# A change to a kernel

A Trainium2 kernel in raw Bass. Each change is traced through the code before it is run; then its result is given, and at the end why.

## The inputs

From the reference program:

~~~python
kernel_name = 'mk_decoder_postln_d2_seqx_r4_9d2732'
~~~

The reference program's inputs, by name, type and shape:

~~~text
x: float32 [4, 512, 256]
ctx_512: float32 [4, 1601, 128]
L0_attn_in_proj_weight: float32 [768, 256]
L0_attn_in_proj_bias: float32 [768]
L0_attn_out_proj_weight: float32 [256, 256]
L0_attn_out_proj_bias: float32 [256]
L0_xattn_Wq: float32 [256, 256]
L0_xattn_bq: float32 [256]
L0_xattn_Wk: float32 [128, 256]
L0_xattn_bk: float32 [256]
L0_xattn_Wv: float32 [128, 256]
L0_xattn_bv: float32 [256]
L0_ffn_w_router: float32 [16, 256]
L0_ffn_gate_up_proj: float32 [16, 256, 1024]
L0_ffn_down_proj: float32 [16, 512, 256]
L0_ffn_w_gate: float32 [512, 256]
L0_ffn_w_up: float32 [512, 256]
L0_ffn_w_down: float32 [256, 512]
L1_attn_wq_w: float32 [256, 256]
L1_attn_wq_b: float32 [256]
L1_attn_wk_w: float32 [256, 256]
L1_attn_wk_b: float32 [256]
L1_attn_wv_w: float32 [256, 256]
L1_attn_wv_b: float32 [256]
L1_attn_wo_w: float32 [256, 256]
L1_attn_wo_b: float32 [256]
L1_xattn_Wq: float32 [256, 256]
L1_xattn_bq: float32 [256]
L1_xattn_Wk: float32 [128, 256]
L1_xattn_bk: float32 [256]
L1_xattn_Wv: float32 [128, 256]
L1_xattn_bv: float32 [256]
L1_xattn_Wo: float32 [256, 256]
L1_xattn_bo: float32 [256]
L1_ffn_Wq: float32 [256, 256]
L1_ffn_routers: float32 [255, 256]
L1_ffn_leaf_keys: float32 [256, 256]
L1_ffn_leaf_values: float32 [256, 256]
L1_ffn_Wout_w: float32 [256, 256]
L1_ffn_Wout_b: float32 [256]
~~~

## The kernel

This version passes the check below. Parts that the changes do not touch are left out, as marked.

~~~python
from contextlib import ExitStack
import numpy as np
import concourse.bass as bass
from concourse import mybir
F32 = mybir.dt.float32
BF16 = mybir.dt.bfloat16
I32 = mybir.dt.int32
ALU = mybir.AluOpType
ACT = mybir.ActivationFunctionType
AX = mybir.AxisListType.X
P = 128
B, L, D = 4, 512, 256
N = B * L
T = N // P
TB = L // P
KD = D // P
# ... lines 17 to 21 left out
BANK = 512
# ... lines 23 to 25 left out
GROUPS = B * H // G
# ... lines 27 to 37 left out
ETILES = (N - E) // P + E
CHUNKS = T // 2
PAIR_TILES = lambda c: [2 * c, 2 * c + 1]
# ... lines 41 to 44 left out
class Tail:
    def __init__(self, env, c, name, banks, tiles, kc, behind=0, inputs=True, copied=False, slots=None, scaled=False):
        self.env, self.tiles, self.kc, self.banks, self.behind = env, tiles, kc, banks, behind
        self.tc = tc = len(tiles(0))
        self.ring = ring = TB // tc
        self.slots = slots or (ring, ring, ring)
        self.shared = banks[0] == banks[2]
        sb, sem = env.alloc(c)
# ... lines 53 to 59 left out
        self.s_nm = sem(name + "_nm") if scaled else None
        self.s_cT_ps = sem(name + "_cT_ps")
        self.s_cT = sem(name + "_cT")
        self.s_proj = sem(name + "_proj")
        self.s_pr = sem(name + "_pr") if copied else None
        self.s_xb = sem(name + "_xb")
# ... lines 66 to 71 left out
        self.s_xT_ps = sem(name + "_xT_ps")
# ... lines 73 to 75 left out
        at = self.banks[which] * BANK + c % self.slots[which] * width
        return self.env.PS[:, at:at + width]
    def free(self, engine, sem, c, ring=None):
# ... lines 79 to 81 left out
    def pool_residual(self, pool, c, add):
        x = self.env.x
        for t in self.tiles(c):
            last = pool.tensor_tensor(x[:, t, :], x[:, t, :], add(t), ALU.add)
        last.then_inc(self.s_xb, 1)
# ... lines 87 to 91 left out
    def pe_in(self, pe, c, nat, ready):
        self.free(pe, self.s_cT, c, self.slots[0])
        if self.shared and c > self.behind:
            pe.wait_ge(self.s_xT, c - self.behind)
        for i in range(self.tc):
            ready(i)
            last = self.turn(pe, self.ps(0, c), i, nat(i))
        last.then_inc(self.s_cT_ps, 1)
    def act_in(self, act, c):
        act.wait_ge(self.s_cT_ps, c + 1)
        self.free(act, self.s_proj, c)
        act.activation(self.cT[:, c % self.ring, :, :].rearrange("p k n -> p (k n)"), self.ps(0, c),
                       ACT.Copy).then_inc(self.s_cT, 1)
    def pe_proj(self, pe, c, w, lhs=None):
        if lhs is None:
            pe.wait_ge(self.s_cT, c + 1)
# ... lines 108 to 114 left out
    def act_proj(self, act, c):
        act.wait_ge(self.s_proj, c + 1)
        self.free(act, self.s_xn, c)
        act.activation(self.r[:, c % self.ring, :, :].rearrange("p t n -> p (t n)"), self.ps(1, c),
                       ACT.Copy).then_inc(self.s_pr, 1)
# ... lines 120 to 122 left out
    def dve_add(self, dve, c):
        dve.wait_ge(self.s_pr, c + 1)
        dve.wait_ge(self.s_xb, c + 1)
        r = self.r[:, c % self.ring, :, :]
        dve.tensor_tensor(r, r, self.x_chunk(c), ALU.add).then_inc(self.s_r, 1)
    def dve_sum(self, dve, c, biased=True):
        dve.wait_ge(self.s_proj, c + 1)
        if biased:
            dve.wait_ge(self.s_xb, c + 1)
        self.free(dve, self.s_xn, c)
        dve.tensor_tensor(self.r[:, c % self.ring, :, :], self.ps(1, c).rearrange("p (t n) -> p t n", t=self.tc),
                          self.x_chunk(c), ALU.add).then_inc(self.s_r, 1)
    def dve_stats(self, dve, c, ready=None):
# ... lines 136 to 144 left out
        dve.tensor_scalar(self.ve[:, u, :], self.mv[:, u, :, 1], EPS, None, ALU.add).then_inc(self.s_ve, 1)
# ... lines 146 to 171 left out
    def pe_out(self, pe, c):
# ... lines 173 to 176 left out
        last.then_inc(self.s_xT_ps, 1)
    def act_out(self, act, c):
        act.wait_ge(self.s_xT_ps, c + 1)
# ... lines 180 to 196 left out
class Split:
    def __init__(self, env, c, name, width, bias, dst, slots, ring, rope=None, width_of=None):
        self.env, self.width, self.bias, self.dst, self.rope, self.ring = env, width, bias, dst, rope, ring
        self.width_of = width_of or (lambda n: width)
        self.slots = slots
        self.per = lambda n: sum(len(slot_runs(run)) for run in slots(n))
        sb, sem = env.alloc(c)
# ... lines 204 to 220 left out
    def act_hi(self, act, n, ps):
# ... lines 222 to 224 left out
        if self.rope:
            act.wait_ge(self.s_whole, n + 1)
            act.activation(self.parts[:, u, 0, 0:self.width_of(n)], self.whole[:, u, :], ACT.Copy).then_inc(self.s_hi, 1)
# ... lines 228 to 230 left out
    def act_mid(self, act, n):
        act.wait_ge(self.s_rest, n + 1)
        act.activation(self.parts[:, n % self.ring, 1, 0:self.width_of(n)], self.rest[:, n % self.ring, 0:self.width_of(n)], ACT.Copy).then_inc(self.s_mid, 1)
    def dve_rot(self, dve, n, full, ps_a, ps_b):
# ... lines 235 to 240 left out
        dve.scalar_tensor_tensor(self.tb[:, u, :], ps_b, bb, self.rope(n)[1], ALU.add, ALU.mult).then_inc(self.s_rot, 1)
    def dve_rest(self, dve, n, ps=None):
# ... lines 243 to 249 left out
        else:
            dve.scalar_tensor_tensor(self.rest[:, u, 0:self.width_of(n)], ps, self.bias(n), self.parts[:, u, 0, 0:self.width_of(n)],
                                     ALU.add, ALU.subtract).then_inc(self.s_rest, 1)
    def pool_whole(self, pool, n):
# ... lines 254 to 257 left out
        pool.tensor_tensor(self.whole[:, u, :], self.ta[:, n % 2, :], self.tb[:, n % 2, :], ALU.add).then_inc(self.s_whole, 1)
# ... lines 259 to 279 left out
        self.env = env
        sb, sem = env.alloc(c)
# ... lines 282 to 307 left out
class KeyParts:
    def __init__(self, env, c):
        self.env = env
        sb, sem = env.alloc(c)
# ... lines 312 to 325 left out
    def act_hi(self, act, n):
# ... lines 327 to 330 left out
        act.activation(self.parts[:, u, 0, 0:w_], self.whole[:, u, 0:w_], ACT.Copy).then_inc(self.s_hi, 1)
# ... lines 332 to 338 left out
    def act_mid(self, act, n):
        u, w_ = n % 2, WholeKeys.width(n)
        act.wait_ge(self.s_rest, n + 1)
        act.activation(self.parts[:, u, 1, 0:w_], self.rest[:, u, 0:w_], ACT.Copy).then_inc(self.s_mid, 1)
# ... lines 343 to 355 left out
class Values:
    def __init__(self, env, c, name, items, dst):
        self.env, self.items, self.dst = env, items, dst
        sb, sem = env.alloc(c)
# ... lines 360 to 367 left out
        for n, (b, kts, rows) in enumerate(items):
# ... lines 369 to 375 left out
    def act_copy(self, act, n, ps):
# ... lines 377 to 384 left out
        act.activation(out, ps[0:rows, 0:k * D].rearrange("p (h d) -> p h d", d=HD), ACT.Copy).then_inc(self.s_v, 1)
    def sp_out(self, sp, n):
        b, kts, rows = self.items[n]
        sp.wait_ge(self.s_v, n + 1)
        for i, kt in enumerate(kts):
# ... lines 390 to 394 left out
def l0_attn(nc, env):
    w, PS = env.w, env.PS
    W3 = 3 * D
    tiles = lambda c: [s * TB + c for s in range(B)]
    PAIRS = 4 * TB
    vitems = [(b, kts, ctx_rows(kts[-1])) for b in range(B) for kts in ((0, 1, 2, 3), (4, 5, 6, 7), (8, 9, 10, 11), (12,))]
# ... lines 401 to 406 stand in the diff
        keys = WholeKeys(env, c_)
        val = Values(env, c_, "xv", vitems, env.vx)
        qkv = sb("qkv", [P, 2, B, W3], F32)
# ... lines 410 to 416 left out
        cx = sb("cx", [P, 2, B, D], F32)
        zt = sb("zt", [P, D], F32)
        ones3 = sb("ones3", [3, P], BF16)
        bparts = sb("bparts", [3, W3], BF16)
        brow = sb("brow", [3, 2, W3], F32)
        bpart = sb("bpart", [3, 2, W3], BF16)
        s_const = sem("ld_const")
        s_xT = [sem(f"ld_xT{c}") for c in range(TB)]
        s_x = sem("ld_x")
# ... lines 426 to 433 left out
        s_qkv = sem("a0_qkv")
# ... lines 435 to 437 left out
        s_cx = sem("a0_cx")
        s_used = sem("a0_used")
        s_bkb = sem("c0_bkb")
        s_wps = sem("c0_wps")
# ... lines 442 to 446 left out
        with nc.Block() as block:
            @block.sync
            def _(sp):
# ... lines 450 to 455 left out
                for b in range(B):
                    sp.dma_start(env.ctxT[:, b * CTX:(b + 1) * CTX], env.d["ctxT"][:, b * CTX:(b + 1) * CTX]).then_inc(s_c[b], 16)
                    if b == 0:
                        sp.dma_start(env.x[:, :, :], env.d["x"].rearrange("(t p) n -> p t n", p=P)).then_inc(s_x, 16)
# ... lines 460 to 466 left out
                sp.wait_ge(s_zd, 16 * -(-ETILES // ZR))
            @block.tensor
# ... lines 469 to 483 stand in the diff
                                      start=(k == 0), stop=False)
# ... lines 485 to 491 stand in the diff
                    b, m = divmod(p // 2, KD)
                    if p % (2 * KD) == 0:
                        pe.wait_ge(s_c[b], 16)
                    if p >= 1:
                        pe.wait_ge(keys.s_k, p)
                    k0, k1 = WholeKeys.cut(p)
                    for q in range(k0, k1, BANK):
                        e = min(q + BANK, k1)
                        last = pe.matmul(K_PS[:, q - k0:e - k0], w["x_wk"][:, m * P:(m + 1) * P],
                                         env.ctxT[:, b * CTX + q:b * CTX + e], start=True, stop=True)
                    last.then_inc(keys.s_full, 1)
                    vb, kts, rows = vitems[p]
                    pe.wait_ge(s_c[vb], 16)
                    if p >= 1:
                        pe.wait_ge(val.s_v, p)
                    for j, kt in enumerate(kts):
                        last = pe.matmul(V_PS[0:rows, j * D:(j + 1) * D],
                                         env.ctxT[:, vb * CTX + kt * P:vb * CTX + kt * P + rows], w["x_wv"],
                                         start=True, stop=True)
                    last.then_inc(val.s_full, 1)
# ... lines 512 to 516 left out
                def into(c):
                    tail.pe_in(pe, c, lambda i: cx[:, c % 2, i, :], lambda i: pe.wait_ge(s_cx, c + 1))
                def output(c, read):
                    pe.wait_ge(s_qkv, read)
                    tail.pe_proj(pe, c, lambda k: w["a0_out"][:, k, :])
                def matrices():
# ... lines 523 to 531 left out
                    last.then_inc(s_wps, 1)
# ... lines 533 to 538 left out
                    last.then_inc(s_cps, 1)
                for c in range(TB):
# ... lines 541 to 562 stand in the diff
                tail.pe_out(pe, TB - 1)
            @block.scalar
            def _(act):
                for n, (dst, src) in enumerate(env.loads["a"]):
# ... lines 567 to 570 left out
                act.activation(env.cb[:, :], env.cf[:, 0:P], ACT.Copy)
                def read(c, s):
                    act.wait_ge(s_ps, c * B + s + 1)
# ... lines 574 to 580 stand in the diff
                        act.wait_ge(s_wa, 16 * (len(env.loads["a"]) - 2))
                    keys.act_copy(act, p, K_PS[:, 0:WholeKeys.width(p)], w["x_bk"][:, p // 2 % KD:p // 2 % KD + 1])
                    val.act_copy(act, p, V_PS)
                for s in range(B):
                    read(0, s)
                for c in range(TB):
# ... lines 587 to 593 stand in the diff
                        read(c + 1, 1)
                    if c >= 1:
                        tail.act_proj(act, c - 1)
                    act.wait_ge(s_sh, c + 1)
# ... lines 598 to 612 stand in the diff
                act.activation(env.wf[:, :], W_PS[:, 0:KD * CD + 1], ACT.Copy)
                tail.act_out(act, TB - 1)
            @block.gpsimd
            def _(pool):
                pool.memset(zt[:, :], 0.0).then_inc(s_zt, 1)
# ... lines 618 to 629 stand in the diff
                        tail.pool_rstd(pool, c - 1)
                tail.pool_rstd(pool, TB - 1)
            @block.vector
            def _(dve):
# ... lines 634 to 638 left out
                def attend(c):
                    v5 = qkv[:, c % 2, :, :].rearrange("p s (h n) -> p s h n", n=3 * HD)
                    dve.wait_ge(s_qkv, B * (c + 1))
                    for s in range(B):
                        pr = prod[:, s % 2, :, :].rearrange("p t (h d) -> p t h d", d=HD)
                        link(dve.tensor_tensor(pr, v5[:, s, :, 0:HD].unsqueeze(1).to_broadcast([P, B, H, HD]),
                                               v5[:, :, :, HD:2 * HD], ALU.mult))
                        last = dve.tensor_reduce(sc[:, s, :, :].rearrange("p t h -> p (t h)"),
                                                 prod[:, s % 2, :, :].rearrange("p t (h d) -> p (t h) d", d=HD), AX, ALU.add)
                    link(last)
                    link(dve.tensor_reduce(mx[:, :, :], sc[:, :, :, :].rearrange("p s t h -> p s h t"), AX, ALU.max))
                    dve.tensor_tensor(sc[:, :, :, :], sc[:, :, :, :],
                                      mx[:, :, :].unsqueeze(2).to_broadcast([P, B, B, H]),
# ... lines 652 to 656 left out
                    link(dve.tensor_reduce(sm[:, :, :], ex[:, :, :, :].rearrange("p s t h -> p s h t"), AX, ALU.add))
                    link(dve.reciprocal(rs[:, :, :], sm[:, :, :]))
                    link(dve.tensor_tensor(ex[:, :, :, :], ex[:, :, :, :],
                                           rs[:, :, :].unsqueeze(2).to_broadcast([P, B, B, H]), ALU.mult))
                    if c >= 2:
                        dve.wait_ge(tail.s_cT_ps, c - 1)
                    for s in range(B):
                        pr = prod[:, s % 2, :, :].rearrange("p t (h d) -> p t h d", d=HD)
                        m = dve.tensor_tensor(pr, ex[:, s, :, :].unsqueeze(3).to_broadcast([P, B, H, HD]),
# ... lines 666 to 671 left out
                        link(dve.tensor_tensor(half[:, :, :], prod[:, s % 2, 0:2, :], prod[:, s % 2, 2:4, :], ALU.add))
                        last = dve.tensor_tensor(cx[:, c % 2, s, :], half[:, 0, :], half[:, 1, :], ALU.add)
                    last.then_inc(s_cx, 1)
# ... lines 675 to 684 left out
                dve.scalar_tensor_tensor(bparts[:, :], brow[:, 1, :], env.ident[0:3, 2:3], brow[:, 0, :],
                                         ALU.mult, ALU.add).then_inc(s_bp, 1)
# ... lines 687 to 689 left out
                dve.tensor_copy(bkb[:, :, :], w["c0_bk"].unsqueeze(2).to_broadcast([P, KD, P])).then_inc(s_bkb, 1)
# ... lines 691 to 694 left out
def l0_xattn(nc, env):
    w, PS = env.w, env.PS
# ... lines 697 to 700 left out
    env.logits = M_PS[:, P:P + T * E]
    with ExitStack() as c_:
        sb, sem = env.alloc(c_)
# ... lines 704 to 710 left out
        cx = sb("cx0", [P, T], F32)
# ... lines 712 to 740 left out
        s_xb = sem("c0_xb")
# ... lines 742 to 748 left out
        env.s_fw = sem("f_w")
        ROUNDS = ((0, 8), (8, CT))
        SPLIT = BANK // P
        bank = lambda n: PS[:, n * BANK:(n + 1) * BANK]
        with nc.Block() as block:
# ... lines 754 to 854 left out
            def _(act):
# ... lines 856 to 872 left out
                for t in range(T + 3):
                    if 1 <= t <= T:
                        turned(t - 1, 0)
                    if t >= 3:
                        act.wait_ge(s_xps, t - 2)
                        act.activation(env.xT[:, :, (t - 3) * P:(t - 2) * P],
                                       O_PS[:, D:2 * D].rearrange("p (k n) -> p k n", k=KD), ACT.Copy).then_inc(s_xT, 1)
# ... lines 880 to 892 left out
                    if 1 <= t <= T:
                        act.wait_ge(s_zps, t)
                        act.activation(zT[:, (t - 1) % 2, :], M_PS[:, 0:P], ACT.Copy).then_inc(s_z, 1)
            @block.gpsimd
            def _(pool):
# ... lines 898 to 900 left out
                last.then_inc(s_xb, 1)
# ... lines 902 to 907 left out
            def _(dve):
# ... lines 909 to 925 left out
                def norm(t):
                    dve.wait_ge(s_pr, t + 1)
                    link(dve.reciprocal(rinv[:, t:t + 1], rsum[:, t:t + 1]))
                    if t == 0:
                        dve.wait_ge(s_xb, 1)
                    dve.wait_ge(s_ops, t + 1)
                    dve.scalar_tensor_tensor(r[:, t % 2, :], O_PS[:, 0:D], rinv[:, t:t + 1], env.x[:, t, :],
                                             ALU.mult, ALU.add).then_inc(s_r, 1)
# ... lines 934 to 936 left out
                    dve.tensor_scalar(ve[:, :], mv[:, 1:2], EPS, None, ALU.add).then_inc(s_ve, 1)
# ... lines 938 to 944 left out
                dve.tensor_scalar(cq[:, :], cx[:, :], crow[:, D:D + 1], None, ALU.add).then_inc(s_cq, 1)
# ... lines 946 to 955 left out
def l0_ffn(nc, env, hb):
    w, PS = env.w, env.PS
    R = 3
    with ExitStack() as c_:
        sb, sem = env.alloc(c_)
# ... lines 961 to 981 left out
        LAST = ETILES - 1
# ... lines 983 to 1014 left out
        with ExitStack() as c2:
# ... lines 1016 to 1054 left out
            with nc.Block() as block:
# ... lines 1056 to 1138 left out
                def _(act):
                    def turn(j, u):
# ... lines 1141 to 1143 left out
                        act.activation(xtT[:, u, :, :].rearrange("p k n -> p (k n)"), T_PS[:, 0:D], ACT.Copy).then_inc(s_t, 1)
# ... lines 1145 to 1250 left out
def combine_and_prepare(nc, env, hT, xs, slot, hb):
    w, PS = env.w, env.PS
# ... lines 1253 to 1259 left out
    with ExitStack() as c_:
        _, sem = env.alloc(c_)
# ... lines 1262 to 1264 left out
        s_ga = [sem(f"f_ga{c}", keep=True) for c in range(CHUNKS)]
# ... lines 1266 to 1275 left out
        pair = lambda item: PS[:, (4 + 2 * (item % 2)) * BANK:(6 + 2 * (item % 2)) * BANK]
# ... lines 1277 to 1285 left out
        with nc.Block() as block:
# ... lines 1287 to 1347 left out
            def _(dve):
                for c in range(STEPS):
                    if c < CHUNKS:
# ... lines 1351 to 1354 left out
                        dve.tensor_tensor(tail.r[:, u, :, :], tail.r[:, u, :, :], xs[:, 2 * c:2 * c + 2, :],
                                          ALU.add).then_inc(s_all, 1)
# ... lines 1357 to 1388 left out
    def __init__(self, env, c, name, NK, causal, qp, kp, vp, Q=None):
# ... lines 1390 to 1392 left out
        sb, _ = env.alloc(c)
# ... lines 1394 to 1396 left out
        sb, sem = env.alloc(c)
# ... lines 1398 to 1433 left out
        self.env, self.tail, self.split = env, tail, split
# ... lines 1435 to 1437 left out
        env, (b, m) = self.env, divmod(n, KD)
# ... lines 1439 to 1459 left out
def heads_loop(nc, env, name, hb, OT, keys=None, queries=None):
    PS = env.PS
# ... lines 1462 to 1481 left out
    rest_after = {(1, BEHIND + 1 + 2 * i): n for i, n in enumerate(keys.rest)} if causal else {}
    LATER = range(2 * KD, B * KD)
    project_at = {3 + 2 * (KD * i + k): (n, k) for i, n in enumerate(LATER) for k in range(KD)}
    split_after = {10 + 4 * i: n for i, n in enumerate(LATER)}
# ... lines 1486 to 1489 left out
    def at(g, n):
        return g * U + n + (max(g - 1, 0) + (n > BEHIND and g > 0))
# ... lines 1492 to 1499 left out
    with ExitStack() as c:
        sb, sem = env.alloc(c)
# ... lines 1502 to 1515 left out
        s_1 = sem(name + "_1")
        s_1free = sem(name + "_1free")
# ... lines 1518 to 1523 stand in the diff
        s_exp = sem(name + "_exp")
        s_pv = sem(name + "_pv")
        s_ot = sem(name + "_ot")
        S_PS = lambda p: PS[:, p % 2 * 2 * BANK:(p % 2 + 1) * 2 * BANK].rearrange("p (j n) -> p j n", j=2)
        bank = lambda place: PS[:, (4 + place % R1) * BANK:(5 + place % R1) * BANK]
        M_PS = lambda g: bank(shift_at(g))[0:2 * COLS, 0:P]
        O_PS = PS[:, 7 * BANK:8 * BANK]
        with nc.Block() as block:
# ... lines 1532 to 1569 left out
            def _(pool):
# ... lines 1571 to 1592 left out
                def parts(g):
# ... lines 1594 to 1596 left out
                    pool.tensor_copy(mh[:, :, 0, :], by(g)).then_inc(s_step, 1)
# ... lines 1598 to 1603 stand in the diff
                        parts(g)
                    return
# ... lines 1606 to 1617 left out
            def _(pe):
                def bank_free(place):
                    if place >= R1 and place - R1 in by_scalar:
                        pe.wait_ge(s_mrow, by_scalar[place - R1] + 1)
                    elif place >= R1:
                        pe.wait_ge(s_1free, reduced(place - R1))
                def unit(g, u, n, first):
# ... lines 1625 to 1628 left out
                    tile, to, out = base(h), place(h, 0), bank(at(g, n))
                    if qt is None:
# ... lines 1631 to 1714 left out
            def _(act):
                def output(g):
                    act.wait_ge(s_pv, g * KT + (PR + KT))
                    act.activation(OT[:, g:g + 1, :].rearrange("p g n -> p (g n)"), O_PS, ACT.Copy).then_inc(s_ot, 1)
# ... lines 1719 to 1732 left out
                def row(g):
                    act.wait_ge(s_1, shift_at(g) + 1)
                    act.activation(mrow[:, :], M_PS(g), ACT.Copy).then_inc(s_mrow, 1)
# ... lines 1736 to 1756 left out
            def _(dve):
                def unit(g, n):
# ... lines 1759 to 1762 left out
                    if qt is None:
                        dve.tensor_reduce(part[:, g % 2, col:col + TB, e], src[:, 0:TB * LEFT].rearrange("p (t k) -> p t k", t=TB),
                                          AX, ALU.max).then_inc(s_1free, 1)
                    elif causal:
                        k1 = (qt + 1) * P
                        dve.tensor_tensor_reduce(src[:, 0:k1], src[:, 0:k1], env.later[:, L - k1:L], 1.0, -3e38,
                                                 ALU.add, ALU.max, mx[:, g % 2, col + qt:col + qt + 1]).then_inc(s_1free, 1)
# ... lines 1770 to 1800 left out
                if causal:
                    high(GROUPS - 1)
                    low(GROUPS - 1)
# ... lines 1804 to 1812 stand in the diff
        sb, sem = env.alloc(c_)
        tail = Tail(env, c_, name, (2, 4, 2), PAIR_TILES, KD, behind=3)
        if queries:
            sp_ = Split(env, c_, "xq", L, lambda n: w["x_bq"][:, n % KD:n % KD + 1],
                        lambda n: [a.rearrange("(n p s) l -> n p s l", p=P, s=PROD)[n] for a in env.qx], lambda n: Q_PARTS, 4)
            later = LaterQueries(env, tail, sp_)
            hb.semaphores(sem, "xa")
            s_wd = sem("l1_wd")
            s_ones = sem("l1_ones")
# ... lines 1822 to 1832 stand in the diff
        with nc.Block() as block:
            @block.tensor
            def _(pe):
                def by_query(t):
                    b, i = divmod(t, TB)
                    if t >= 2:
                        pe.wait_ge(s_cx, t - 1)
                    for g in range(G):
                        last = pe.transpose(PS[:, (t % 2) * BANK + g * P:(t % 2) * BANK + (g + 1) * P],
                                            OT[:, b * G + g, i * P:(i + 1) * P], env.ident)
                    last.then_inc(s_ops, 1)
                def query_block(n):
# ... lines 1845 to 1856 stand in the diff
                            by_query(t)
                    for n in blocks_at(c):
                        query_block(n)
                    if 3 <= c < CHUNKS + 3:
                        pe.wait_ge(tail.s_cT, min(c, CHUNKS))
                        tail.pe_out(pe, c - 3)
                    if 1 <= c <= CHUNKS:
                        tail.pe_proj(pe, c - 1, lambda k: wo[:, k, :])
                    if c < CHUNKS:
                        tail.pe_in(pe, c, lambda i: cx[:, (2 * c + i) % 4, :], lambda i: pe.wait_ge(s_cx, 2 * c + i + 1))
            @block.scalar
            def _(act):
                for c in range(STEPS):
                    for n in blocks_at(c):
                        sp_.act_hi(act, n, Q_PS(n))
                    if 3 <= c < CHUNKS + 3:
                        tail.act_out(act, c - 3)
                    if c < CHUNKS:
                        tail.act_in(act, c)
# ... lines 1876 to 1878 left out
            def _(pool):
                pool.wait_ge(s_bias, 1)
                for c in range(STEPS):
                    if c < CHUNKS:
                        tail.pool_residual(pool, c, lambda t: bo)
                    if queries and c < 2 * hb.RING:
                        pool.wait_ge(tail.s_xb, c + 1)
                        hb.ones_tile(pool, c // 2, c % 2).then_inc(s_ones, 1)
                        pool.wait_ge(s_ones, c + 1)
                    if 1 <= c <= CHUNKS:
# ... lines 1889 to 1892 left out
            def _(dve):
                def context(t):
                    if t >= 4:
                        dve.wait_ge(tail.s_cT_ps, t // 2 - 1)
                    o = PS[:, (t % 2) * BANK:(t % 2 + 1) * BANK].rearrange("p (h n) -> p h n", n=VW)
                    dve.wait_ge(s_ops, t + 1)
                    dve.reciprocal(rc[:, t % 2, :], o[:, :, HD:HD + 1].rearrange("p h n -> p (h n)")).then_inc(s_rc, 1)
# ... lines 1900 to 1908 stand in the diff
                            context(t)
                    if 2 <= c < CHUNKS + 2:
                        tail.dve_apply(dve, c - 2)
                    if 1 <= c <= CHUNKS:
                        tail.dve_sum(dve, c - 1)
# ... lines 1914 to 1916 left out
            if queries:
                @block.sync
                def _(sp):
# ... lines 1920 to 1930 left out
                    for n in range(KD, 2 * KD):
# ... lines 1932 to 1938 stand in the diff
    DEPTH = 8
    OUT, GATES, LEAVES, TREE, LAST = 2, 3, 4, 5, 6
# ... lines 1941 to 1970 stand in the diff
        with nc.Block() as block:
            @block.tensor
            def _(pe):
                def by_query(t):
                    b, i = divmod(t, TB)
                    if t >= 2:
                        pe.wait_ge(s_cx, t - 1)
                    for g in range(G):
                        last = pe.transpose(O_PS(t)[:, g * P:(g + 1) * P], OT[:, b * G + g, i * P:(i + 1) * P], env.ident)
                    last.then_inc(s_ops, 1)
# ... lines 1981 to 1987 stand in the diff
                        for k in range(KD):
# ... lines 1989 to 2006 stand in the diff
                        tree.pe_in(pe, c, lambda i: leaf[:, c % 2, i, :], lambda i: pe.wait_ge(s_leaf, c + 1))
                    if s == 1:
                        for n, (a, b_, width) in enumerate((("d_wq", "d_rT", NG), ("d_lvT", "d_woT", D))):
# ... lines 2010 to 2013 left out
                                                     start=(k == 0), stop=(k == KD - 1))
# ... lines 2015 to 2023 stand in the diff
                def gates(c):
# ... lines 2025 to 2028 left out
                    for e, sign in enumerate((-1.0, 1.0)):
# ... lines 2030 to 2035 stand in the diff
                        tree.act_in(act, s - TREE)
                    if at(s, GATES) is not None:
                        gates(s - GATES)
                    if s == 1:
# ... lines 2040 to 2065 stand in the diff
            def _(dve):
                steps = [0]
# ... lines 2068 to 2071 left out
                def context(t):
                    if t >= 4:
                        dve.wait_ge(proj.s_cT_ps, t // 2 - 1)
                    o = O_PS(t).rearrange("p (h n) -> p h n", n=VW)
                    dve.wait_ge(s_ops, t + 1)
                    dve.reciprocal(rc[:, t % 2, :], o[:, :, HD:HD + 1].rearrange("p h n -> p (h n)")).then_inc(s_rc, 1)
                    dve.wait_ge(s_rc, t + 1)
                    dve.tensor_tensor(cx[:, t % 4, :].rearrange("p (h d) -> p h d", d=HD), o[:, :, 0:HD],
                                      rc[:, t % 2, :].unsqueeze(2).to_broadcast([P, H, HD]), ALU.mult).then_inc(s_cx, 1)
                def leaves(c):
                    dve.wait_ge(s_og, c + 1)
                    if c >= 2:
                        dve.wait_ge(tree.s_cT_ps, c - 1)
                    above = og[:, c % 2, :, 0, :]
                    for level in range(1, DEPTH):
                        n = 1 << level
                        dst = leaf[:, c % 2, :, :] if level == DEPTH - 1 else lp[:, level % 2, :, 0:2 * n]
                        last = dve.tensor_tensor(dst.rearrange("p t (n e) -> p t n e", e=2),
                                                 above.unsqueeze(3).to_broadcast([P, 2, n, 2]),
                                                 og[:, c % 2, :, n - 1:2 * n - 1, :], ALU.mult)
                        above = dst
# ... lines 2093 to 2114 stand in the diff
            @block.sync
            def _(sp):
                for c in range(CHUNKS):
                    ts = PAIR_TILES(c)
                    sp.wait_ge(tree.s_xn, c + 1)
                    sp.dma_start(env.d["out"][ts[0] * P:(ts[-1] + 1) * P, :].rearrange("(t p) n -> p t n", p=P),
                                 env.x[:, ts[0]:ts[-1] + 1, :]).then_inc(s_out, 16)
                sp.wait_ge(s_out, 16 * CHUNKS)
CF = 3 * P + 2 * E + ETILES + 4 * L
CF_FIRST = 3 * P + 2 * E + ETILES
MATS = {
# ... lines 2126 to 2128 left out
    "s_wq": (D, D, "1"), "s_wk": (D, D, "1"), "s_wv": (D, D, "1"), "s_wo": (D, D, "1"),
    "x_wq": (D, D, "1"), "x_wo": (D, D, "1"),
    "d_wq": (D, D, "d"), "d_rT": (D, D - 1, "d"), "d_lvT": (D, D, "d"), "d_woT": (D, D, "d"),
}
ROWS = {"a0_bout": "a", "c0_bv": "c", "s_bo": "1", "x_bo": "1", "d_bout": "d"}
COLS = {"x_bk": "a", "c0_bq": "c", "c0_bk": "c", "s_bq": "1", "s_bk": "1", "x_bq": "1", "s_bv": "1", "x_bv": "1"}
def build(nc, d):
    env = Env()
    env.d = d
    with ExitStack() as ctx:
        layer_sems = []
        def alloc(c):
            def sb(name, shape, dt):
                return c.enter_context(nc.sbuf_tensor(name, shape, dt))
            def sem(name, keep=False):
                handle = nc.alloc_semaphore(name)
                if not keep:
                    layer_sems.append(handle)
                return handle
            return sb, sem
        def next_layer():
            with nc.Block() as block:
                @block.sync
                def _(sp):
                    numbers = sorted(handle.num for handle in layer_sems)
                    first = numbers[0]
                    for n, number in enumerate(numbers):
# ... lines 2156 to 2161 left out
        env.alloc, env.next_layer = alloc, next_layer
        sb, sem = alloc(ctx)
        scratch = lambda name, shape, dt: nc.dram_tensor(name, shape, dt, kind="Internal").ap()
        env.kw = scratch("kw", (B * D, CTX), F32)
        env.kx = scratch("kx", (B * D, 3, CTX), BF16)
        env.qx = scratch("qx", (2, B * H * HALF, L), BF16)
        env.vx = scratch("vx", (GROUPS, CTX, G * VW), F32)
        env.ks = scratch("ks", (B * D * len(SLOTS["k"]), L), BF16)
        env.qs = scratch("qs", (B * D * len(SLOTS["q"]), L), BF16)
        env.vs = scratch("vs", (GROUPS, L, G * VW), F32)
        env.xg = scratch("xg", (ETILES * P, D), F32)
        env.yg = scratch("yg", (ETILES * P, D), F32)
        env.xg_t = env.xg.rearrange("(j p) n -> j p n", p=P)
        env.yg_t = env.yg.rearrange("(j p) n -> j p n", p=P)
        env.gu_t, env.dn_t = d["f_gu"], d["f_dn"]
        psum = ctx.enter_context(nc.psum_tensor("psum", [P, 8 * BANK], F32))
        env.PS = psum[:, :]
        env.x = sb("x_sb", [P, T, D], F32)
        env.xT = sb("xT_sb", [P, KD, N], F32)
        env.cf = sb("cf_sb", [P, CF], F32)
        env.cb = sb("cb_sb", [P, P], BF16)
        mh = sb("mhalf", [P, TB], F32)
        env.mhalf = mh[:, :]
        at = 0
# ... lines 2186 to 2189 left out
        env.ident, env.tri, env.ones, env.iota16, env.thr16, env.iota32, env.cos, env.sin, env.sin_neg, env.later = parts
        env.identb = env.cb[:, :]
        env.w, env.loads = {}, {"a": [], "c": [], "f": [], "1": [], "d": []}
# ... lines 2193 to 2239 left out
        def slots(a, name):
            rows = a.rearrange("(g h r) l -> g r h l", g=GROUPS, h=G)
            return lambda g, half: rows[g][HD * FIRST_SLOT[name][half]:HD * FIRST_SLOT[name][half] + HALF]
        sa = HeadBuffers(env, ctx, "sa", L, True, slots(env.qs, "q"), slots(env.ks, "k"), env.vs)
        later_keys = l0_ffn(nc, env, sa)
        weights("d", ctx, big)
        with ExitStack() as c1:
            sb1, _ = alloc(c1)
            OT = sb1("OT", [P, GROUPS, L], F32)
# ... lines 2249 to 2257 stand in the diff
    at = 0
    def put(a):
# ... lines 2260 to 2262 left out
    put(np.eye(P, dtype=np.float32))
# ... lines 2264 to 2276 left out
def kernel(**inputs):
# ... lines 2278 to 2284 left out
    arrays = {
# ... lines 2286 to 2295 left out
        "s_bv": cols(a["L1_attn_wv_b"]), "s_wo": c(a["L1_attn_wo_w"]), "s_bo": c(a["L1_attn_wo_b"]),
        "x_wq": c(a["L1_xattn_Wq"]), "x_bq": cols(a["L1_xattn_bq"]), "x_wk": c(a["L1_xattn_Wk"]),
        "x_bk": cols(a["L1_xattn_bk"]), "x_wv": c(a["L1_xattn_Wv"]), "x_bv": cols(a["L1_xattn_bv"]),
        "x_wo": c(a["L1_xattn_Wo"]), "x_bo": c(a["L1_xattn_bo"]),
# ... lines 2300 to 2310 left out
~~~

## The check

Each version is built for the chip and then run in the instruction-level simulator with its race detector on. The run must end, and the outputs must be finite and agree with the reference within bounds. A version can fail by a data race, a semaphore race, a deadlock, NaN or inf, wrong values, a read of memory that it has not written, or a refusal by the build. The simulator fills memory that was never written with NaN and refuses most reads of bytes that still belong to an earlier tile. The race detector takes semaphore waits and drains, with what follows from them, as order. Queue order serves between TensorE's matmuls and transposes, except in the row-tile case below; on another engine it does not order a compute instruction's write after an earlier compute instruction's read, whatever the distance. It also counts as data races, when nothing orders them, two engines on one PSUM bank and 32-partition quadrant, reads included; two matmuls from different row tiles of one tiling mode into one bank and quadrant; and two Pool instructions in which different Q7 cores both read or both write the same 16 partitions, the cores being counted from each operand's start partition. A wait on an engine's compute instruction covers its earlier compute instructions. Most reads of SBUF or PSUM bytes last written under another tensor's name are refused, padding included.

## Change 1, to the kernel above

~~~diff
--- before.py
+++ after.py
@@ -401,6 +401,8 @@
     assert PAIRS == len(vitems) == WholeKeys.PIECES
     V_PS = PS[:, 4 * BANK:6 * BANK]
     K_PS = PS[:, 6 * BANK:8 * BANK]
+    Q_BANK = lambda c, s: 4 if c == 0 and s % 2 else 0
+    PAIRS_AFTER = (((0,), (), (1,), ()), ((2,), (3,), (), (4,)), ((5,), (6,), (7,), (8,)), ((9,), (10, 11), (12, 13), (14, 15)))
     with ExitStack() as c_:
         sb, sem = env.alloc(c_)
         tail = Tail(env, c_, "t0", (2, 0, 2), tiles, KD, copied=True)
@@ -469,15 +471,18 @@
             def _(pe):
                 def project(c, s):
                     n = c * B + s
-                    if n >= 1:
+                    if c >= 1:
                         pe.wait_ge(s_qkv, n)
+                    elif n >= 2:
+                        pe.wait_ge(s_qkv, n - 1)
                     if s == 0:
                         pe.wait_ge(s_xT[c], 16 * KD)
                     if s == 2 and c >= 2:
                         pe.wait_ge(tail.s_pr, c - 1)
                     t = s * TB + c
+                    bank = lambda e: (Q_BANK(c, s) + e) * BANK
                     for e in range(2):
-                        o = PS[:, e * BANK:e * BANK + W3 // 2]
+                        o = PS[:, bank(e):bank(e) + W3 // 2]
                         cols = slice(e * W3 // 2, (e + 1) * W3 // 2)
                         for k in range(KD):
                             pe.matmul(o, env.xT[:, k, t * P:(t + 1) * P], w["a0_in"][:, k, cols],
@@ -485,7 +490,7 @@
                     if n == 0:
                         pe.wait_ge(s_bp, 1)
                     for e in range(2):
-                        last = pe.matmul(PS[:, e * BANK:e * BANK + W3 // 2], ones3[:, :],
+                        last = pe.matmul(PS[:, bank(e):bank(e) + W3 // 2], ones3[:, :],
                                          bparts[:, e * W3 // 2:(e + 1) * W3 // 2], start=False, stop=True)
                     last.then_inc(s_ps, 1)
                 def pair(p):
@@ -541,22 +546,26 @@
                     ahead = c + 1 < TB
                     if ahead:
                         project(c + 1, 0)
-                    pair(4 * c)
+                    for p in PAIRS_AFTER[c][0]:
+                        pair(p)
                     if c >= 1:
                         into(c - 1)
                     if ahead:
                         project(c + 1, 1)
                     if c >= 1:
                         output(c - 1, B * (c + 1) + 2 if ahead else B * TB)
-                    pair(4 * c + 1)
+                    for p in PAIRS_AFTER[c][1]:
+                        pair(p)
                     if ahead:
                         project(c + 1, 2)
-                    pair(4 * c + 2)
+                    for p in PAIRS_AFTER[c][2]:
+                        pair(p)
                     if c >= 1:
                         tail.pe_out(pe, c - 1)
                     if ahead:
                         project(c + 1, 3)
-                    pair(4 * c + 3)
+                    for p in PAIRS_AFTER[c][3]:
+                        pair(p)
                 into(TB - 1)
                 output(TB - 1, B * TB)
                 matrices()
@@ -574,7 +583,7 @@
                     if c >= 2 and s == 0:
                         act.wait_ge(s_used, c - 1)
                     act.activation(qkv[:, c % 2, s, :].rearrange("p (e n) -> p e n", e=2),
-                                   PS[:, 0:2 * BANK].rearrange("p (e n) -> p e n", e=2)[:, :, 0:W3 // 2],
+                                   PS[:, Q_BANK(c, s) * BANK:(Q_BANK(c, s) + 2) * BANK].rearrange("p (e n) -> p e n", e=2)[:, :, 0:W3 // 2],
                                    ACT.Copy).then_inc(s_qkv, 1)
                 def pair(p):
                     if p == 0:
@@ -587,7 +596,8 @@
                     ahead = c + 1 < TB
                     if ahead:
                         read(c + 1, 0)
-                    pair(4 * c)
+                    for p in PAIRS_AFTER[c][0]:
+                        pair(p)
                     if c >= 1:
                         tail.act_in(act, c - 1)
                     if ahead:
@@ -598,15 +608,18 @@
                     act.activation(ex[:, :, :, :].rearrange("p a b h -> p (a b h)"),
                                    sc[:, :, :, :].rearrange("p a b h -> p (a b h)"), ACT.Exp,
                                    scale=SCALE).then_inc(s_ex, 1)
-                    pair(4 * c + 1)
+                    for p in PAIRS_AFTER[c][1]:
+                        pair(p)
                     if ahead:
                         read(c + 1, 2)
-                    pair(4 * c + 2)
+                    for p in PAIRS_AFTER[c][2]:
+                        pair(p)
                     if c >= 1:
                         tail.act_out(act, c - 1)
                     if ahead:
                         read(c + 1, 3)
-                    pair(4 * c + 3)
+                    for p in PAIRS_AFTER[c][3]:
+                        pair(p)
                 tail.act_in(act, TB - 1)
                 tail.act_proj(act, TB - 1)
                 act.wait_ge(s_wps, 1)
@@ -618,12 +631,12 @@
                 pool.memset(env.mhalf, -0.5)
                 val.pool_init(pool)
                 pool.wait_ge(s_zt, 1)
+                pool.wait_ge(s_x, 16)
                 for i in range(0, ETILES, ZR):
                     n = min(ZR, ETILES - i)
                     pool.dma_start(env.xg[i * P:(i + n) * P, :].rearrange("(a p) n -> p a n", p=P),
                                    zt[:, :].unsqueeze(1).to_broadcast([P, n, D])).then_inc(s_zd, 16)
                 pool.wait_ge(s_wa, 16 * (len(env.loads["a"]) - 2))
-                pool.wait_ge(s_x, 16)
                 for c in range(TB):
                     tail.pool_residual(pool, c, lambda t: w["a0_bout"])
                     if c >= 1:
@@ -1518,6 +1531,7 @@
         if not causal:
             s_cuts = sem(name + "_cuts")
             s_mrow = sem(name + "_mrow")
+            s_xb = sem(name + "_xb")
         s_step = sem(name + "_step")
         s_mh = sem(name + "_mh")
         s_2 = sem(name + "_2")
@@ -1598,6 +1612,10 @@
                     pool.wait_ge(s_step, g + 1)
                     pool.tensor_tensor(mh[:, :, 1, :], by(g), mh[:, :, 0, :], ALU.subtract).then_inc(s_mh, 1)
                 if not causal:
+                    for t in range(T):
+                        last = pool.tensor_tensor(env.x[:, t, :], env.x[:, t, :], env.w["x_bo"], ALU.add)
+                    last.then_inc(s_xb, 1)
+                    pool.wait_ge(s_xb, 1)
                     for g in range(GROUPS):
                         if 2 <= g <= GROUPS - R + 1:
                             reload_v(g - 2, (g - 2) % R)
@@ -1804,9 +1822,10 @@
                     shift(GROUPS - 1)
                 else:
                     of_cuts(GROUPS - 1)
-def heads_tail(nc, env, name, OT, wo, bo, bv, hb=None):
+def heads_tail(nc, env, name, OT, here, later_, hb=None):
     w, PS = env.w, env.PS
     queries = hb is not None
+    wo, bo = w[here + "_wo"], w[here + "_bo"]
     STEPS = CHUNKS + 3
     blocks_at = lambda c: range((c - 5) // 2 * KD, (c - 3) // 2 * KD) if queries and c in (5, 7) else ()
     with ExitStack() as c_:
@@ -1822,11 +1841,11 @@
         Q_PS = lambda n: PS[:, (6 + n % 2) * BANK:(7 + n % 2) * BANK]
         rc = sb(name + "_rc", [P, 2, H], F32)
         cx = sb(name + "_cx", [P, 4, D], F32)
-        bvb = sb(name + "_bvb", [P, KD, P], F32)
+        bvb = sb(name + "_bvb", [P, 2, KD, P], F32)
         s_bvb = sem(name + "_bvb")
         s_bps = sem(name + "_bps")
         s_bias = sem(name + "_bias")
-        B_PS = PS[:, 7 * BANK:7 * BANK + D]
+        B_PS = lambda n: PS[:, 7 * BANK + n * D:7 * BANK + (n + 1) * D]
         s_ops = sem(name + "_ops")
         s_rc = sem(name + "_rc")
         s_cx = sem(name + "_cx")
@@ -1845,12 +1864,13 @@
                     if n >= 2:
                         sp_.freed(pe, n - 2)
                     else:
-                        pe.wait_ge(s_bias, 1)
+                        pe.wait_ge(s_bias, 2)
                     later.project(pe, n, Q_PS(n))
-                pe.wait_ge(s_bvb, 1)
-                for k in range(KD):
-                    last = pe.matmul(B_PS, bvb[:, k, :], wo[:, k, :], start=(k == 0), stop=(k == KD - 1))
-                last.then_inc(s_bps, 1)
+                for n, of in enumerate((here, later_)):
+                    pe.wait_ge(s_bvb, n + 1)
+                    for k in range(KD):
+                        last = pe.matmul(B_PS(n), bvb[:, n, k, :], w[of + "_wo"][:, k, :], start=(k == 0), stop=(k == KD - 1))
+                    last.then_inc(s_bps, 1)
                 for c in range(STEPS):
                     if c < CHUNKS:
                         for t in PAIR_TILES(c):
@@ -1900,9 +1920,11 @@
                     dve.wait_ge(s_rc, t + 1)
                     dve.tensor_tensor(cx[:, t % 4, :].rearrange("p (h d) -> p h d", d=HD), o[:, :, 0:HD],
                                       rc[:, t % 2, :].unsqueeze(2).to_broadcast([P, H, HD]), ALU.mult).then_inc(s_cx, 1)
-                dve.tensor_copy(bvb[:, :, :], bv.unsqueeze(2).to_broadcast([P, KD, P])).then_inc(s_bvb, 1)
-                dve.wait_ge(s_bps, 1)
-                dve.tensor_tensor(bo, B_PS, bo, ALU.add).then_inc(s_bias, 1)
+                for n, of in enumerate((here, later_)):
+                    dve.tensor_copy(bvb[:, n, :, :], w[of + "_bv"].unsqueeze(2).to_broadcast([P, KD, P])).then_inc(s_bvb, 1)
+                dve.wait_ge(s_bps, 2)
+                for n, of in enumerate((here, later_)):
+                    dve.tensor_tensor(w[of + "_bo"], B_PS(n), w[of + "_bo"], ALU.add).then_inc(s_bias, 1)
                 for c in range(STEPS):
                     if c < CHUNKS:
                         for t in PAIR_TILES(c):
@@ -1932,7 +1954,7 @@
                         sp_.sp_out(sp, n)
                     sp.wait_ge(s_wd, 16 * len(env.loads["d"]))
     return later if queries else None
-def l1_out(nc, env, OT, wo, bo, bv):
+def l1_out(nc, env, OT, wo):
     w, PS = env.w, env.PS
     M = D
     NG = M - 1
@@ -1941,30 +1963,26 @@
     STEPS = CHUNKS + LAST + 1
     with ExitStack() as c_:
         sb, sem = env.alloc(c_)
-        proj = Tail(env, c_, "t4", (2, 4, 2), PAIR_TILES, KD, behind=1, slots=(2, 1, 2), scaled=True)
+        proj = Tail(env, c_, "t4", (2, 4, 2), PAIR_TILES, KD, behind=3, slots=(2, 1, 2), scaled=True)
         tree = Tail(env, c_, "t5", (6, 7, 5), PAIR_TILES, KD, slots=(1, 1, 1), scaled=True)
         rc = sb("t4_rc", [P, 2, H], F32)
         cx = sb("t4_cx", [P, 4, D], F32)
-        bvb = sb("t4_bvb", [P, KD, P], F32)
         wr = sb("wr", [P, KD, M], F32)
         lw = sb("lw", [P, KD, D], F32)
         og = sb("og", [P, 2, 2, M, 2], F32)
         lp = sb("lp", [P, 2, 2, M // 2], F32)
         leaf = sb("leaf", [P, 2, 2, M], F32)
-        s_bvb = sem("t4_bvb")
-        s_bps = sem("t4_bps")
-        s_bias = sem("t4_bias")
         s_ops = sem("t4_ops")
         s_rc = sem("t4_rc")
         s_cx = sem("t4_cx")
         s_wps = sem("d_wps")
         s_w = sem("d_w")
+        s_lw = sem("d_lw")
         s_gps = sem("d_gps")
         s_og = sem("d_og")
         s_dve = sem("d_dve")
         s_leaf = sem("d_leaf")
         s_out = sem("d_out")
-        B_PS = PS[:, 7 * BANK:7 * BANK + D]
         O_PS = lambda t: PS[:, t % 2 * BANK:(t % 2 + 1) * BANK]
         G_PS = PS[:, 5 * BANK:6 * BANK]
         at = lambda s, behind: s - behind if 0 <= s - behind < CHUNKS else None
@@ -1981,7 +1999,7 @@
                 def gates(c):
                     pe.wait_ge(proj.s_xT, c + 1)
                     if c == 0:
-                        pe.wait_ge(s_w, 2)
+                        pe.wait_ge(s_w, 1)
                     else:
                         pe.wait_ge(s_og, c)
                     for i, t in enumerate(PAIR_TILES(c)):
@@ -1989,18 +2007,18 @@
                             last = pe.matmul(G_PS[:, i * M:i * M + NG], env.xT[:, k, t * P:(t + 1) * P], wr[:, k, 0:NG],
                                              start=(k == 0), stop=(k == KD - 1))
                     last.then_inc(s_gps, 1)
-                pe.wait_ge(s_bvb, 1)
-                for k in range(KD):
-                    last = pe.matmul(B_PS, bvb[:, k, :], wo[:, k, :], start=(k == 0), stop=(k == KD - 1))
-                last.then_inc(s_bps, 1)
+                for t in PAIR_TILES(0):
+                    by_query(t)
                 for s in range(STEPS):
+                    if s < CHUNKS:
+                        proj.pe_in(pe, s, lambda i: cx[:, (2 * s + i) % 4, :], lambda i: pe.wait_ge(s_cx, 2 * s + i + 1))
                     if at(s, 1) is not None:
                         proj.pe_proj(pe, s - 1, lambda k: wo[:, k, :])
-                    if s < CHUNKS:
-                        for t in PAIR_TILES(s):
+                    if s + 1 < CHUNKS:
+                        for t in PAIR_TILES(s + 1):
                             by_query(t)
                     if at(s, OUT) is not None:
-                        pe.wait_ge(proj.s_cT, s - OUT + 1)
+                        pe.wait_ge(proj.s_cT, min(s + 1, CHUNKS))
                         proj.pe_out(pe, s - OUT)
                     if at(s, TREE) is not None:
                         c = s - TREE
@@ -2015,9 +2033,9 @@
                             last.then_inc(s_wps, 1)
                     if at(s, GATES) is not None:
                         gates(s - GATES)
-                    if s < CHUNKS:
-                        proj.pe_in(pe, s, lambda i: cx[:, (2 * s + i) % 4, :], lambda i: pe.wait_ge(s_cx, 2 * s + i + 1))
                     if at(s, LAST) is not None:
+                        if s == LAST:
+                            pe.wait_ge(s_lw, 1)
                         tree.pe_proj(pe, s - LAST, lambda k: lw[:, k, :])
             @block.scalar
             def _(act):
@@ -2030,6 +2048,8 @@
                         last = act.activation(og[:, c % 2, :, 0:NG, e], logits, ACT.Sigmoid, scale=sign)
                     last.then_inc(s_og, 1)
                 for s in range(STEPS):
+                    if s < CHUNKS:
+                        proj.act_in(act, s)
                     if at(s, OUT) is not None:
                         proj.act_out(act, s - OUT)
                     if at(s, TREE) is not None:
@@ -2040,26 +2060,15 @@
                         act.wait_ge(s_wps, 1)
                         act.activation(wr[:, :, 0:NG], PS[:, 5 * BANK:6 * BANK].rearrange("p (k n) -> p k n", k=KD)[:, :, 0:NG],
                                        ACT.Copy).then_inc(s_w, 1)
-                        act.wait_ge(s_wps, 2)
-                        act.activation(lw[:, :, :], PS[:, 6 * BANK:7 * BANK].rearrange("p (k n) -> p k n", k=KD),
-                                       ACT.Copy).then_inc(s_w, 1)
-                    if s < CHUNKS:
-                        proj.act_in(act, s)
                     if at(s, 1) is not None:
                         proj.act_apply(act, s - 1)
                     if at(s, LAST + 1) is not None:
                         tree.act_apply(act, s - LAST - 1)
             @block.gpsimd
             def _(pool):
-                pool.wait_ge(s_bias, 1)
                 for s in range(STEPS):
                     if at(s, 1) is not None:
                         proj.pool_rstd(pool, s - 1)
-                    if s < CHUNKS:
-                        proj.pool_residual(pool, s, lambda t: bo)
-                    if at(s, OUT + 1) is not None:
-                        pool.wait_ge(proj.s_xT_ps, s - OUT)
-                        tree.pool_residual(pool, s - OUT - 1, lambda t: w["d_bout"])
                     if at(s, LAST) is not None:
                         tree.pool_rstd(pool, s - LAST)
             @block.vector
@@ -2093,22 +2102,25 @@
                         if level < DEPTH - 1:
                             link(last)
                     last.then_inc(s_leaf, 1)
-                dve.tensor_copy(bvb[:, :, :], bv.unsqueeze(2).to_broadcast([P, KD, P])).then_inc(s_bvb, 1)
-                dve.wait_ge(s_bps, 1)
-                dve.tensor_tensor(bo, B_PS, bo, ALU.add).then_inc(s_bias, 1)
+                for t in PAIR_TILES(0):
+                    context(t)
                 for s in range(STEPS):
                     if at(s, 1) is not None:
-                        proj.dve_sum(dve, s - 1)
+                        proj.dve_sum(dve, s - 1, biased=False)
                         proj.dve_stats(dve, s - 1)
-                    if s < CHUNKS:
-                        for t in PAIR_TILES(s):
+                    if s + 1 < CHUNKS:
+                        for t in PAIR_TILES(s + 1):
                             context(t)
+                    if s == 1:
+                        dve.wait_ge(s_wps, 2)
+                        dve.tensor_tensor(lw[:, :, :], PS[:, 6 * BANK:7 * BANK].rearrange("p (k n) -> p k n", k=KD),
+                                          w["d_bout"].unsqueeze(1).to_broadcast([P, KD, D]), ALU.add).then_inc(s_lw, 1)
                     if at(s, 1) is not None:
                         proj.dve_offset(dve, s - 1)
                     if at(s, LEAVES) is not None:
                         leaves(s - LEAVES)
                     if at(s, LAST) is not None:
-                        tree.dve_sum(dve, s - LAST)
+                        tree.dve_sum(dve, s - LAST, biased=False)
                         tree.dve_stats(dve, s - LAST)
                     if at(s, LAST + 1) is not None:
                         tree.dve_offset(dve, s - LAST - 1)
@@ -2249,9 +2261,9 @@
             heads_loop(nc, env, "sa", sa, OT, keys=later_keys)
             with ExitStack() as c2:
                 xa = HeadBuffers(env, c2, "xa", CTX, False, stacks(env.qx), kx_part, env.vx, Q=sa.Q)
-                later = heads_tail(nc, env, "t3", OT, env.w["s_wo"], env.w["s_bo"], env.w["s_bv"], xa)
+                later = heads_tail(nc, env, "t3", OT, "s", "x", xa)
                 heads_loop(nc, env, "xa", xa, OT, queries=later)
-            l1_out(nc, env, OT, env.w["x_wo"], env.w["x_bo"], env.w["x_bv"])
+            l1_out(nc, env, OT, env.w["x_wo"])
 def constants():
     f = np.zeros((P, CF), np.float32)
     i = np.arange(P)
~~~

### Trace

1. The hunks, in the diff's order.
 - l0_attn: `Q_BANK` puts the c=0 odd-s projections in banks 4-5; `PAIRS_AFTER` respreads the 16 pairs.
 - `project`: new `s_qkv` waits and `bank(e)`.
 - PE and ACT loops walk `PAIRS_AFTER`; ACT `read` uses `Q_BANK`.
 - Pool: the `s_x` wait moves ahead of the zeroing DMAs.
 - heads_loop: `s_xb`, and for xa a Pool add of `x_bo` into `env.x`.
 - heads_tail: both bias products, `bvb` [P,2,KD,P], `B_PS(n)` in bank 7, `s_bias` to 2.
 - l1_out: bias work dropped, `proj` behind=3, PE/ACT/DVE steps reordered, `lw` on DVE with `d_bout`, new `s_lw`, both `dve_sum` with biased=False.
 - build: call arguments.

2. Q banks. project(0,0) writes banks 0-1 and project(0,1) banks 4-5, with no `s_qkv` wait. project(0,2), n=2, waits `s_qkv`>=1, so read(0,0) has left banks 0-1. project(0,3) waits >=2, so read(0,1) has left banks 4-5. project(1,0), n=4, waits >=4, all reads done. Could V_PS (banks 4-5) be written by pair(0) under a read? pair(0) follows project(1,0) on PE, behind that wait of 4. ACT's slice `Q_BANK*BANK:(Q_BANK+2)*BANK` matches the PE's address. `V_PS` matmuls use start=True, so earlier bits there do not matter.

3. For c>=1 `project` waits `s_qkv`>=n as before. The tail's projection has tc=4 and fills banks 0-1; `output(c-1, B*(c+1)+2)` waits for read(c+1,1), and project(c+1,2) waits `s_pr`>=c. These lines are untouched.

4. Pairs. Flattened, the tuple is 0,1 | 2,3,4 | 5..8 | 9..15: sixteen in order, and both engines use the same positions. PE at c=0: project(1,0), pair 0, project(1,1), project(1,2), pair 1, project(1,3). ACT: read(1,0), pair 0, read(1,1), exp, read(1,2), pair 1, read(1,3). Does pair 11 hang on `keys.s_k`>=11? ACT copies pair 10 at the same position, before anything that depends on PE's later work. Last trip: 9, into(2), output(2), 10-11, 12-13, pe_out(2), 14-15; ACT: 9, act_in(2), act_proj(2), exp, 10-11, 12-13, act_out(2), 14-15. The orders agree. Contexts arrive by `s_c[p//4]`, from SP DMAs that wait on none of this in the printed lines. After pair 15, output(3) needs act_in(3), which is behind ACT's pair 15, so `matrices` stays behind it.

5. Pool's `s_x` wait: the x DMA is issued by SP after ctx 0, and SP waits `s_zd` only at its end. No cycle.

6. heads_tail. DVE copies bvb[:,0] (`s_bvb` 1) and bvb[:,1] (2); PE waits 1, then 2, writing bank 7 columns 0-255 and 256-511. Does the second group's start harm the first? The first group is finished, and the Trainium skill's PSUM page says `first_mm` clears bits and not data. DVE reads only after `s_bps`>=2, so no collision. It then adds into `s_bo` (`s_bias` 1) and `x_bo` (2). Pool waits 1 and reads only `s_bo`, which the first add finished. Bank 7 is reused as Q_PS(1) after `s_bias`>=2. One PSUM input per add is legal. `x_bv`, `x_wo` and `x_bo` are in load group "1" with `s_wo` and `s_bv`; the wait on that group is left out, so nothing is concluded from it beyond the shared group. bvb grows 1 KiB per partition and l1_out's leaves.

7. xa loop. Pool adds the corrected `x_bo` to sixteen separate x slices, each once, in place, both operands SBUF, start partition 0. It comes in a block after heads_tail's, whose tail wrote x. Does anyone else in this block read x? The queries are projected from `env.xT`, and no printed line of the block names `env.x`. `s_xb` is waited on after its inc. "xa_xb" is a name no printed line repeats. `if not causal` covers both allocation and use.

8. l1_out, banks 2-3. pe_in(s) and pe_out(s-2) share bank 2+s%2. pe_in(s) meets pe_out(s-4), copied when `s_xT`>=s-3: behind=3 gives exactly c-3 (s=4 waits 1; s=7 waits 4). pe_out(s-3), issued in between, uses the other bank. pe_out(s-2) in the same step must not overwrite pe_in(s): `min(s+1, CHUNKS)` on `s_cT` covers it (s=2 waits 3; s=8 waits 8). At s=8 pe_out(6) follows pe_out(4) in bank 2, and gates(4) at step 7 waited `s_xT`>=5.

9. Progress in l1_out. DVE makes contexts 0,1 first; PE by_query 0,1 first. Step 0: pe_in(0) waits `s_cx` 2, by_query(2,3) wait 1 and 2; DVE context 2,3. Step 1: pe_in(1) waits `s_cx` 4, ACT act_in(1), pe_proj(0), by_query(4,5), then the weight products; DVE sums chunk 0, context(4) waits `s_cT_ps`>=1, then lw waits `s_wps` 2. Middle s=5: pe_in(5) needs DVE step 4, which needs leaves(0) only after its contexts; pe_out(3) needs act_apply(3), ACT step 4. Last steps: by_query stops at s=6, pe_in at 7, tree.pe_proj runs at s=6..13. No wait points to a later step of its own chain.

10. Does lw lose its protection now that gates wait `s_w`>=1? Gates use only wr and bank 5, both released by ACT's single inc. Bank 6 is next written by tree.pe_in(0) at s=5, behind `s_leaf`>=1; leaves(0) is on DVE at step 4, after the lw read at step 1, and a wait on an engine's compute instruction covers its earlier compute instructions. The PE reads lw at s=6 after `s_lw`. `d_bout` is a row broadcast over [P,KD,D], one PSUM and one SBUF input: legal.

11. Values. Adding `d_bout` to every lw row adds it times the sum of leaves. og holds sigmoid(x) and sigmoid(-x), and the eight levels multiply to 256 leaves summing to 1, so the bias appears once. The x_bo bias is in x from the xa loop once; both pool_residual calls are gone.

12. biased=False drops `s_xb`. Is tree.dve_sum's read of x still ordered after proj.act_apply? tree.s_proj(c) comes from PE, which earlier issued gates(c), waiting `proj.s_xT`>=c+1, the copy of the pe_out that transposed that x. pe_out's own waits are left out, yet it reads the same x. proj.dve_sum reads x across the block boundary from Pool's add.

13. No step followed a fault to an end. The riskiest access is tree.pe_in(0) rewriting bank 6 after DVE's lw read, closed by `pe.wait_ge(s_leaf, c + 1)`; next is behind=3, closed by step 8. The remaining doubt is the left-out semaphore and space accounting and the load wait for group "1". A pass is expected.

Verdict before the run: it passes the check (chance of passing: 85 in 100).

### Result

The version passed the check. It also gave the right result on a Trainium2 chip.

## Why change 1 passed

A near version failed with a data race:

~~~text
PsumBankConflict: PSUM bank conflict (core 0): DVE READ(psum) and the earlier PE WRITE(psum) both use PSUM bank 7, partitions 0-31, and nothing orders them: the earlier instruction is PE instruction #2806 and engine DVE is only synchronized with PE instructions through #2804.
Prior Instruction I-9179 :  PE Matmult out=[dt.float32@psum_set+3840:[[4096, 128], [1, 256]]] in=[dt.float32@x_wo_sb_set+256:[[512, 128], [1, 256]], dt.float32@t3_bvb_set+384:[[512, 128], [1, 128]]] start_tensor_calc=False stop_tensor_calc=True tile_size=(128, 128) tile_position=(0, 0)  update:S[t3_bps]++1
[cut]
~~~

From that version to this one:

~~~diff
--- before.py
+++ after.py
@@ -1923,6 +1923,6 @@
                 for n, of in enumerate((here, later_)):
                     dve.tensor_copy(bvb[:, n, :, :], w[of + "_bv"].unsqueeze(2).to_broadcast([P, KD, P])).then_inc(s_bvb, 1)
+                dve.wait_ge(s_bps, 2)
                 for n, of in enumerate((here, later_)):
-                    dve.wait_ge(s_bps, n + 1)
                     dve.tensor_tensor(w[of + "_bo"], B_PS(n), w[of + "_bo"], ALU.add).then_inc(s_bias, 1)
                 for c in range(STEPS):
~~~

The tightest place is the bias work in `heads_tail`. `B_PS(0)` and `B_PS(1)` are columns 0-255 and 256-511 of the same bank 7. The columns are disjoint, but the check counts two engines on one bank and 32-partition quadrant as a race, reads included. The PSUM page says the same of the chip: disjoint columns of one bank still collide.

The line that keeps it right is `dve.wait_ge(s_bps, 2)`, placed before both adds. Each PE group increments `s_bps` once, so 2 means both groups have finished before DVE reads either half.

The near version waited `n + 1` inside the loop. Its first add started at `s_bps` 1, while the second group could still be writing. The message fits. The PE write is at 3840 = 7 * 512 + 256, which is `B_PS(1)`, and its operand `t3_bvb` at 384 is n=1, k=1. DVE was ordered only through PE #2804 and the write is #2806, two matmuls (KD = 2) later. The DVE instruction is not named in the excerpt; it is likely the add that reads `B_PS(0)`.

Before the change there was one product in bank 7 and one wait of 1, so no second writer existed. Later, Q_PS(1) reuses bank 7 only after `pe.wait_ge(s_bias, 2)`.

The trace in hindsight. The forecast was right. Step 6 decided it: "DVE reads only after `s_bps`>=2, so no collision" is the exact guard the near version lacked, though the closing step ranked bank 6 and behind=3 as riskier. 

Step 8's counts agree with the code: c=4 waits 1, c=7 waits 4, and `min(s+1, CHUNKS)` gives 3 at s=2 and 8 at s=8. Step 6's bank 7 halves match the message's 3840.

The load wait for group "1" (step 6), the unseen waits of `pe_out` (step 12) and the semaphore and space accounting rested on left-out lines. The pass settles them for this build.

To carry over. When a second matmul group is put into the free half of a PSUM bank, check that another engine's first read of that bank waits for the last group's increment, or that the second group waits for the reads before it, since order is needed per bank and 32-partition quadrant, not per column range.
